# A change to a kernel

A Trainium2 kernel in raw Bass. Each change is traced through the code before it is run; then its result is given, and at the end why.

## The inputs

From the reference program:

~~~python
kernel_name = 'mk_adaln_d1_jaxref_r8_0e0a1a'
~~~

The reference program's inputs, by name, type and shape:

~~~text
L0_attn_hidden_states: float32 [32, 256, 128]
L0_attn_w_q: float32 [32, 128]
L0_attn_w_k: float32 [32, 128]
L0_attn_w_v: float32 [32, 128]
L0_attn_w_o: float32 [128, 32]
L0_attn_gate: float32 [1]
L0_attn_memory: float32 [32, 32]
L0_attn_memory_norm: float32 [32]
L0_ffn_w_gate: float32 [8, 128]
L0_ffn_W1: float32 [8, 128, 512]
L0_ffn_b1: float32 [8, 512]
L0_ffn_W2: float32 [8, 512, 128]
L0_ffn_b2: float32 [8, 128]
L0_c: float32 [32, 128]
L0_wmod: float32 [128, 768]
~~~

## The kernel

This version passes the check below. Parts that the changes do not touch are left out, as marked.

~~~python
import concourse.bass as bass
from concourse import mybir
from contextlib import ExitStack
import numpy as np
def build_adaln_block(nc, A):
    f32, f16 = mybir.dt.float32, mybir.dt.float16
    i32, u32 = mybir.dt.int32, mybir.dt.uint32
    ALU, ACT, AX = mybir.AluOpType, mybir.ActivationFunctionType, mybir.AxisListType
    ds = bass.ds
    BATCH, SEQ, D = 32, 256, 128
    DM = 32
    E, FF = 8, 512
    TOK = 128
    TILES = BATCH * SEQ // TOK
    PAIRS = BATCH // 2
    PT = 4
    W = D + 1
    LN_EPS, CLIP = 1e-5, 1e-6
    GPAIRS = (4, 4, 4, 4)
    GROUPS = len(GPAIRS)
    PAIRS_TO = [sum(GPAIRS[:g + 1]) for g in range(GROUPS)]
    GT = tuple(n * PT for n in GPAIRS)
    G0 = tuple(PT * n - m for n, m in zip(PAIRS_TO, GT))
    GTM = max(GT)
    NB = E * (E - 1) // 2
    CAP = TILES * TOK + TOK
    BLOCKS = TILES + NB - 1
    NOWHERE = NB * CAP // TOK
    SLOT, SH = 2 * TOK, 2
    RING = 4
    SLOTS = (2 * BLOCKS + E) // SH
    LAG = 2 * RING
    BODY = 2 * RING
    TURNS = SLOTS // BODY
    CH = 4
    CHUNKS = TILES // CH
    YRING = 8
    LN1 = (0, 2 * PT, 6 * PT, TILES)
    NORMS = [0] + [n // PT for n in LN1[1:-1]]
    EARLY = 2
    LOOPED = 4
    ZS = 8
    ZEROS = -(-BLOCKS // ZS)
    KB = FF // 128
    ctx = ExitStack()
    with ctx:
        def sb(name, shape, dt):
            return ctx.enter_context(nc.sbuf_tensor(name, shape, dt))
        def pb(name, shape, dt):
            return ctx.enter_context(nc.psum_tensor(name, shape, dt))
        def sem(name):
            return ctx.enter_context(nc.semaphore(name))
        X = sb("X", [128, TILES * D], f32)
        GA = sb("GA", [128, BATCH * D], f32)
        ROW = sb("ROW", [128, TILES * 2 * D], f16)
# ... lines 56 to 73 left out
        MEMO = sb("MEMO", [4 * DM, PAIRS, W], f32)
        MR = sb("MR", [4 * DM, 2, W], f32)
# ... lines 76 to 84 left out
        ATT = sb("ATT", [128, 8 * PT * D], f32)
        def attention(n, m=1):
            return ATT[:, n * PT * D:(n + m) * PT * D]
        XN, HT = (attention(n, 2).rearrange("p (b c) -> p b c", b=2) for n in (0, 2))
        T1, XN2, H2T = (attention(n) for n in (4, 6, 7))
        RL = sb("RL", [128, SEQ], f32)
        EX = sb("EX", [128, SEQ], f32)
        SIG = sb("SIG", [128, 2, SEQ], f32)
        KT = sb("KT", [128, 2, SEQ], f32)
        VP = sb("VP", [128, 2, PT, W], f32)
        AM = sb("AM", [128, 2, 3 * TOK], f32)
        DN = sb("DN", [128, 8], f32)
        RC = sb("RC", [128, 8], f32)
# ... lines 98 to 100 left out
        HH = sb("HH", [128, PT * TOK], f16)
        HL = sb("HL", [128, PT * TOK], f16)
        identh = sb("identh", [128, 128], f16)
        wgh = sb("wgh", [128, 2 * E], f16)
        LGT = sb("LGT", [128, TILES * E], f32)
        RT = sb("RT", [128, 7, GTM * E], f32)
        RB = sb("RB", [128, 3, GTM * NB], f32)
        RS = sb("RS", [128, 15, GTM], f32)
        OH = sb("OH", [128, GTM * NB], f16)
        CW = sb("CW", [128, TILES, 2], f32)
        PID = sb("PID", [128, TILES], f32)
        PLACE = sb("PLACE", [128, TILES], f32)
        POSX = sb("POSX", [128, TILES], u32)
        POSY = sb("POSY", [128, TILES], u32)
# ... lines 115 to 118 left out
        QUANT = sb("QUANT", [128, NB, 3], f32)
        GRID = sb("GRID", [128, E, E, 3], f32)
        INC = sb("INC", [128, 6, E * E], f32)
        HIT = sb("HIT", [128, 4, 2, E * E], f32)
# ... lines 123 to 127 left out
        VAL = sb("VAL", [128, 4, 2], f32)
        EXPT = sb("EXPT", [1, TOK], i32)
        LOADS = sb("LOADS", [1, SH * TOK], i32)
        STORES = sb("STORES", [1, SH * TOK], i32)
        PADS = sb("PADS", [1, NB], i32)
# ... lines 133 to 135 left out
        notfirst = sb("notfirst", [128, GTM * NB], f32)
        upper = sb("upper", [128, 128], f16)
        onesh = sb("onesh", [128, 128], f16)
        WST = sb("WST", [128, 2, E * FF], f32)
        W1S, W2S = (WST[:, n, :].bitcast(f16) for n in range(2))
        WT = sb("WT", [128, 2 * FF], f32)
        WS = ROW[:].bitcast(f32)[:, TILES * D - FF:]
        YG = ROW[:].bitcast(f32)
        b1T = sb("b1T", [128, E * KB], f32)
        b2B = sb("b2B", [128, E * D], f32)
        w_bound = sb("w_bound", [128, 4], f32)
        w_bound_all = sb("w_bound_all", [128, 4], f32)
        f_scales = sb("f_scales", [128, 20], f32)
        zero = sb("zero", [128, 2 * D], f32)
        flag = sb("flag", [1, CHUNKS], f32)
        XT = WT[:].bitcast(f16).rearrange("p (r c) -> p r c", r=4)
        G = attention(0, 4).rearrange("p (r c) -> p r c", r=2)
        GH, GL = (attention(n, 2).bitcast(f16).rearrange("p (r c) -> p r c", r=2) for n in (4, 6))
        YR = VP[:].rearrange("p a b c -> p (a b c)")[:, 0:RING * SH * D].rearrange("p (r c) -> p r c", r=RING)
# ... lines 155 to 162 left out
        xbuf = nc.dram_tensor("pair_rows", [NB * CAP + TOK, 2 * D], f16).ap()
        ybuf = nc.dram_tensor("pair_out", [(BLOCKS + SH * SLOTS + 1) * TOK, 2 * D], f32).ap()
        gsc = nc.dram_tensor("gate_rows", [BATCH, 2 * D], f32).ap()
# ... lines 166 to 172 left out
        mod_mm, prep_mm, ga_mm, memo_ready, fold_ready = (sem("mod_mm"), sem("prep_mm"), sem("ga_mm"), sem("memo_ready"),
                                                            sem("fold_ready"))
        mod_ready, gr_ready, w_ready = sem("mod_ready"), sem("gr_ready"), sem("w_ready")
        ln1_var, ln1_ln, ln1_exp, ln1_ready = sem("ln1_var"), sem("ln1_ln"), sem("ln1_exp"), sem("ln1_ready")
        mr_in = [sem(f"mr_in{j}") for j in range(2)]
        bnd_ready, bnd_all, wb_ready, wb_all = sem("bnd_ready"), sem("bnd_all"), sem("wb_ready"), sem("wb_all")
        ws_scaled, ws_own, ws_high, ws_ready = sem("ws_scaled"), sem("ws_own"), sem("ws_high"), sem("ws_ready")
        xn_ready, xn_turned, hT_ready = sem("xn_ready"), sem("xn_turned"), sem("hT_ready")
        qk_done, rl_link, er_ready, sig_ready, kt_ready = (sem("qk_done"), sem("rl_link"), sem("er_ready"),
                                                           sem("sig_ready"), sem("kt_ready"))
        v_done, vp_ready, sc_done, av_done = sem("v_done"), sem("vp_ready"), sem("sc_done"), sem("av_done")
        am_ready, am_side, mem_done = sem("am_ready"), sem("am_side"), sem("mem_done")
        rc_link, rc_ready, t1_ready, t2_ready = sem("rc_link"), sem("rc_ready"), sem("t1_ready"), sem("t2_ready")
# ... lines 186 to 201 left out
        block = ctx.enter_context(nc.Block())
        def ge(eng, s, v):
            if isinstance(v, int) and v <= 0:
                return
            eng.wait_ge(s, v)
        def links(eng, s, base):
            n = [0]
            def link(ins):
                n[0] += 1
                ins.then_inc(s, 1)
                eng.wait_ge(s, base + n[0])
            return link
        def steps(eng, step, route, after={}, first_loop={}, last=lambda: None):
            for p in range(-1, 4):
                step(p, p % 2, p // 2)
                after.get(p, lambda: None)()
            for first, end, kind, g in ((0, 1, first_loop, 0), (1, 2, first_loop, None), (2, 3, {}, 1), (3, 5, {}, 2)):
                with eng.Fori(first, end) as n:
                    for k in range(2):
                        step(2 * n + 4 + k, k, n + 2, **kind)
                if g is not None:
                    route(g)
            for p in range(PAIRS - 2, PAIRS + 2):
                step(p, p % 2, p // 2)
            last()
            route(GROUPS - 1)
        def ffn_loop(eng, stages):
            offsets = [d for d, _, needs in stages if needs]
            held = [eng.alloc_register(f"expert{k}") for k in range(BODY)]
            free = max(2, -min(offsets))
            def fetch(n, lo):
                count = RING
                if isinstance(n, int):
                    count = min(count, SLOTS - BODY * n - lo)
                if count > 0:
                    eng.load(held[lo:lo + count], EXPT[0:1, ds(BODY * n + lo, count)])
            def turn(n, steps=BODY):
                static = isinstance(n, int)
                for k in range(steps):
                    if k == free:
                        fetch(n, RING)
                    if k == RING + free:
                        fetch(n + 1, 0)
                    for d, run, needs in stages:
                        t, m = BODY * n + k + d, (k + d) // RING
                        if not static or 0 <= t < SLOTS:
                            run(t, (k + d) % RING, 2 * n + m,
                                eng.snap(held[(k + d) % BODY], min_val=0, max_val=E - 1) if needs else None)
            fetch(0, 0)
            turn(0)
            with eng.Fori(1, TURNS) as n:
                turn(n)
            turn(TURNS, SLOTS - TURNS * BODY - min(d for d, _, _ in stages))
        def bisect(bounds, x):
            return sum(b <= x for b in bounds)
        def stored(k, slots):
            return len(range(k, slots, RING))
        def has(p):
            return not isinstance(p, int) or 0 <= p < PAIRS
        def product(kind, b, t, lo=0):
            o = (2 * kind + b) * 512 + t * W
            return psA[:, o + lo:o + W]
        LOCAL, MEMORY = 0, 1
        @block.sync
        def _(sp):
# ... lines 267 to 286 left out
            sp.dma_start(b1T[:], A["b1T"]).then_inc(w_in, 16)
            sp.dma_start(b2B[:], A["b2"].rearrange("(o e) d -> o (e d)", o=1).broadcast_to([128, E * D])).then_inc(w_in, 16)
            xrows = xbuf.rearrange("(n r) d -> n r d", r=TOK)
            yrows = ybuf.rearrange("r (s d) -> (r s) d", s=SH)
            taken = [sp.alloc_register(f"block{k}") for k in range(SH * RING)]
            given = [sp.alloc_register(f"rows{k}") for k in range(SH * RING)]
            def load(n, k):
                t = RING * n + k
                ge(sp, up_done, t - RING + 1)
                for h in range(SH):
                    b = sp.snap(taken[SH * k + h], min_val=0, max_val=NOWHERE)
                    sp.dma_start_transpose(XT[:, k, h * SLOT:(h + 1) * SLOT].rearrange("p (c r) -> p c r", c=2),
                                           xrows[b]).then_inc(xt_in[k], 16)
            def store(n, k):
                t = RING * n + k
                sp.wait_ge(y_ready, t + 1)
                for h in range(SH):
                    r = sp.snap(given[SH * k + h], min_val=0, max_val=SH * TOK * (BLOCKS + SH * SLOTS))
                    sp.dma_start(yrows[ds(r, SH * TOK), :].rearrange("(p s) d -> p s d", s=SH)[:, 0, :],
                                 YR[:, k, h * D:(h + 1) * D]).then_inc(y_out[k], 16)
# ... lines 307 to 313 left out
                    sp.load(given, STORES[0:1, ds(SH * RING * (n - LAG // RING), SH * RING)])
                for k in range(RING):
                    if k in loads:
                        load(n, k)
                    if k in stores:
                        store(n - LAG // RING, k)
            def clear(n):
                if n < ZEROS:
                    a, b = n * ZS, min((n + 1) * ZS, BLOCKS)
                    rows = ybuf[a * TOK:b * TOK, :].rearrange("(t p) d -> p t d", p=128)
                    sp.dma_start(rows, zero[:].rearrange("p (o d) -> p o d", o=1).broadcast_to([128, b - a, 2 * D])
                                 ).then_inc(zeroed, 16)
            sp.wait_ge(zero_ready, 1)
            blank = zero[:].bitcast(f16)[:, 0:2 * D]
            sp.dma_start(xrows[NOWHERE], blank).then_inc(nowhere_in, 16)
            for p in range(LOOPED, PAIRS):
                sp.wait_ge(fold_ready, p - EARLY + 1)
                if p > LOOPED + 1:
                    sp.wait_ge(mem_done, p - 1)
                sp.dma_start(MR[:, p % 2, :], MEMO[:, p, :]).then_inc(mr_in[p % 2], 16)
                clear(p - LOOPED)
            sp.wait_ge(ws_ready, 2 * E + 4)
            sp.wait_ge(v_done, PAIRS)
            sp.dma_start(GA[:].rearrange("p (b d) -> p b d", d=D),
                         gsc[:, D:2 * D].rearrange("(o b) d -> o b d", o=1).broadcast_to([128, BATCH, D])).then_inc(gb_in, 16)
            sp.wait_ge(pads_ready, 1)
            for p in range(0, NB, RING):
                sp.load(taken[0:RING], PADS[0:1, p:p + RING])
                for k in range(RING):
                    r = sp.snap(taken[k], min_val=0, max_val=NB * CAP - TOK)
                    sp.dma_start(xbuf[ds(r, TOK), :], blank).then_inc(padded, 16)
            sp.wait_ge(table_ready, 1)
            sp.wait_ge(zeroed, 16 * ZEROS)
            sp.wait_ge(nowhere_in, 16)
            sp.wait_ge(scattered, 16 * TILES)
            sp.wait_ge(padded, 16 * NB)
            ring(0)
# ... lines 351 to 356 left out
            with sp.Fori(0, CHUNKS) as c:
                sp.wait_ge(mixed, c + 1)
                sp.dma_start(outv[c], X[:, ds(c * CH * D, CH * D)].rearrange("p (t d) -> p t d", d=D)).then_inc(out_done, 16)
            sp.wait_ge(out_done, 16 * CHUNKS)
            for k in range(RING):
                sp.wait_ge(y_out[k], 16 * SH * stored(k, SLOTS))
        @block.gpsimd
        def _(pool):
            nc.gpsimd.memset(ones[:], 1.0).then_inc(ones_ready, 1)
            nc.gpsimd.memset(ident[:], 0.0).then_inc(ones_ready, 1)
            nc.gpsimd.memset(mask[:], 1.0).then_inc(ones_ready, 1)
            pool.wait_ge(ones_ready, 3)
            nc.gpsimd.affine_select(out=ident[:], in_=ident[:], compare_op=ALU.not_equal, fill=1.0, base=0,
                                    pattern=[[-1, 128]], channel_multiplier=1).then_inc(const_ready, 1)
            nc.gpsimd.affine_select(out=mask[:], in_=mask[:], compare_op=ALU.is_ge, fill=0.0, base=0,
                                    pattern=[[1, TOK]], channel_multiplier=-1).then_inc(const_ready, 1)
            nc.gpsimd.memset(VP[:, :, :, 0:1], 1.0).then_inc(const_ready, 1)
            pool.wait_ge(const_ready, 3)
            nc.gpsimd.tensor_copy(identh[:], ident[:]).then_inc(const_ready, 1)
            nc.gpsimd.memset(MEMO[:], 0.0).then_inc(const_ready, 1)
            nc.gpsimd.memset(zero[:], 0.0).then_inc(zero_ready, 1)
            nc.gpsimd.memset(onesh[:], 1.0).then_inc(iota_done, 1)
            nc.gpsimd.memset(upper[:], 1.0).then_inc(iota_done, 1)
            nc.gpsimd.memset(notfirst[:], 1.0).then_inc(iota_done, 1)
            io = iotaf[:].bitcast(i32)
            lists = ((iota_e, GTM * E, [[0, GTM], [1, E]], 0, 0), (iota_b, NB, [[1, NB]], 1 - NB, 0), (base, NB, [[CAP, NB]], 0, 0),
                     (fill, NB, [[CAP, NB]], 0, 0), (place_u, SH, [[1, SH]], 0, SH))
            for n, (t, size, pattern, low, up) in enumerate(lists):
                if n:
                    pool.wait_ge(iota_done, 3 + 2 * n)
                nc.gpsimd.iota(io[:, 0:size], pattern=pattern, base=low, channel_multiplier=up).then_inc(iota_done, 1)
                pool.wait_ge(iota_done, 4 + 2 * n)
                nc.gpsimd.tensor_copy(t[:], io[:, 0:size]).then_inc(iota_done, 1)
            nc.gpsimd.memset(GRID[:], 0.0).then_inc(grid_const, 1)
            nc.gpsimd.memset(side[:], 1.0).then_inc(grid_const, 1)
            nc.gpsimd.memset(later[:], 1.0).then_inc(grid_const, 1)
            pool.wait_ge(grid_const, 3)
            grid = lambda t: t[:].rearrange("p (e f) -> p e f", f=E)
            nc.gpsimd.affine_select(out=grid(side), in_=grid(side), compare_op=ALU.is_gt, fill=0.0, base=0,
# ... lines 396 to 401 left out
            nc.gpsimd.affine_select(out=nf, in_=nf, compare_op=ALU.is_gt, fill=0.0, base=0,
                                    pattern=[[0, NB], [1, GTM]], channel_multiplier=0).then_inc(route_const, 1)
            pool.wait_ge(bnd_ready, 1)
            nc.gpsimd.partition_all_reduce(bound_all[:, 0:3], bound[:, 0:3], 128, bass.bass_isa.ReduceOp.max).then_inc(bnd_all, 1)
            pool.wait_ge(bnd_all, 1)
            pool.wait_ge(ga_in, 16)
            pool.wait_ge(w_ready, 1)
            for p in range(EARLY, PAIRS):
                ge(pool, fold_ready, p - EARLY)
                for b in range(2):
                    h = slice(b * 64, b * 64 + DM)
                    nc.gpsimd.tensor_tensor(MEMO[h, p, 1:W], GA[h, (2 * p + b) * D:(2 * p + b + 1) * D], memo[h, :],
                                            ALU.mult).then_inc(memo_ready, 1)
                pool.wait_ge(memo_ready, 2 * (p - EARLY + 1))
                pair = GA[:, 2 * p * D:2 * (p + 1) * D].rearrange("p (b d) -> p b d", b=2)
                nc.gpsimd.tensor_tensor(pair, pair, wvo[:].rearrange("p (o d) -> p o d", o=1).broadcast_to([128, 2, D]),
                                        ALU.mult).then_inc(fold_ready, 1)
            pool.wait_ge(wb_ready, 1)
            nc.gpsimd.partition_all_reduce(w_bound_all[:, 0:3], w_bound[:, 0:3], 128, bass.bass_isa.ReduceOp.max).then_inc(wb_all, 1)
            pool.wait_ge(ws_ready, 1)
            for c in range(2 * E):
                w = WST[:, c // E, c % E * FF:(c % E + 1) * FF]
                parts = w.bitcast(f16)
                if c % 2:
                    wt = WS
                    nc.gpsimd.tensor_tensor(wt, w, f_scales[:, c // E:c // E + 1].broadcast_to([128, FF]),
                                            ALU.mult).then_inc(ws_own, 1)
                    pool.wait_ge(ws_own, c // 2 + 1)
                else:
                    wt = WT[:, c // 2 % 2 * FF:(c // 2 % 2 + 1) * FF]
                    pool.wait_ge(ws_scaled, c // 2 + 1)
                nc.gpsimd.tensor_copy(parts[:, 0:FF], wt).then_inc(ws_high, 1)
                pool.wait_ge(ws_high, c + 1)
                nc.gpsimd.tensor_tensor(parts[:, FF:2 * FF], wt, parts[:, 0:FF], ALU.subtract).then_inc(ws_ready, 1)
                pool.wait_ge(ws_ready, c + 5)
            def scatter(g):
                pool.wait_ge(pos_ready, g + 1)
                pool.wait_ge(row_ready, PAIRS_TO[g])
                for t in range(G0[g], G0[g] + GT[g]):
                    nc.gpsimd.indirect_dma_start(
                        xbuf, bass.IndirectOffsetOnAxis(ap=POSX[:, t:t + 1], axis=0),
                        ROW[:, t * 2 * D:(t + 1) * 2 * D], None).then_inc(scattered, 16)
            def gather(c):
                if c >= YRING:
                    pool.wait_ge(mixed, c - YRING + 1)
                for t in range(CH):
                    o, i = ((c % YRING) * CH + t) * 2 * D, c * CH + t
                    nc.gpsimd.indirect_dma_start(
                        YG[:, o:o + 2 * D], None, ybuf[0:BLOCKS * TOK, :],
                        bass.IndirectOffsetOnAxis(ap=POSY[:, i:i + 1], axis=0)).then_inc(gathered[c % 2], 16)
            def landed(c):
                pool.wait_ge(gathered[c % 2], 16 * CH * (c // 2 + 1))
                nc.gpsimd.memset(flag[:, c:c + 1], 0.0).then_inc(rows_in, 1)
            pool.wait_ge(nowhere_in, 16)
            for g in range(GROUPS):
                scatter(g)
            pool.wait_ge(scattered, 16 * TILES)
            pool.wait_ge(posy_ready, 1)
            for k in range(RING):
                pool.wait_ge(y_out[k], 16 * SH * stored(k, SLOTS))
            for c in range(CHUNKS):
                gather(c)
# ... lines 464 to 467 left out
        def _(act):
            nc.scalar.preload_act_table_set("natural_log_exp_and_others")
            act.wait_ge(c_in, 16)
            nc.scalar.activation(c_den[:], cT[:], ACT.Exp, scale=-1.0).then_inc(c_exp, 1)
            act.wait_ge(small_in, 16 * 7)
            nc.scalar.activation(gate_terms[:, 0:1], gate[:], ACT.Exp, scale=-1.0).then_inc(g_exp, 1)
            def scale_weights(n, k):
                c = 8 * n + 2 * k
                ge(act, ws_ready, c + 1)
                nc.scalar.activation(WT[:, k % 2 * FF:(k % 2 + 1) * FF], WST[:].rearrange("p n c -> p (n c)")[:, ds(c * FF, FF)],
                                     ACT.Copy, scale=f_scales[:, ds(n, 1)]).then_inc(ws_scaled, 1)
            def rows(s):
                ge(act, parts_turned, s + 1)
                nc.scalar.activation(ROW[:, ds(s * PT * 2 * D, PT * 2 * D)], psH[:].bitcast(f16), ACT.Copy).then_inc(row_ready, 1)
            def first_norm(n):
                a, b = LN1[n:n + 2]
                act.wait_ge(ln1_var, n + 1)
                nc.scalar.activation(ln1_scratch[:, a:b], ln1_scratch[:, 2 * TILES + a:2 * TILES + b], ACT.Ln).then_inc(ln1_ln, 1)
                act.wait_ge(ln1_ln, n + 1)
                nc.scalar.activation(rstd1[:, a:b], ln1_scratch[:, a:b], ACT.Exp, scale=-0.5).then_inc(ln1_exp, 1)
            first_norm(0)
            def step(p, j, half, weights=False):
                q, r = p - 1, p - 2
                if has(r):
                    ge(act, var_ready, r + 1)
                    nc.scalar.activation(rstd2[:, 1, :], rstd2[:, 0, :], ACT.Ln).then_inc(ln2_ln, 1)
                    ge(act, ln2_ln, r + 1)
                    nc.scalar.activation(rstd2[:, 2, :], rstd2[:, 1, :], ACT.Exp, scale=-0.5).then_inc(ln2_exp, 1)
                if has(p - 3):
                    rows(p - 3)
                if has(p):
                    ge(act, qk_done, p + 1)
                    ge(act, sig_ready, p)
                    nc.scalar.activation(RL[:], psQK[:, 0:SEQ], ACT.Relu, scale=-1.0).then_inc(rl_link, 1)
                    ge(act, rl_link, p + 1)
                    nc.scalar.activation(EX[:], RL[:], ACT.Exp, scale=-1.0).then_inc(er_ready, 1)
                if has(q):
                    ge(act, am_ready, q + 1)
                    nc.scalar.activation(AM[:, :, TOK:SEQ], psS.rearrange("p (b c) -> p b c", b=2)[:, :, TOK:SEQ],
                                         ACT.Copy).then_inc(am_side, 1)
                if has(r):
                    ge(act, xn2_turned, r + 1)
# ... lines 510 to 518 left out
                    ge(act, parts_turned, r)
                    nc.scalar.activation(HH[:], H2T[:], ACT.Copy).then_inc(hi_ready, 1)
                if has(p + 1):
                    if isinstance(p, int) and p + 1 in NORMS:
# ... lines 523 to 529 left out
                if has(p):
                    ge(act, sig_ready, p + 1)
                    for b in range(2):
                        last = nc.scalar.activation(KT[b * 64:b * 64 + DM, j, :], SIG[b * 64 + DM:b * 64 + 64, j, :],
                                                    ACT.Copy)
                    last.then_inc(kt_ready, 1)
                if weights:
                    scale_weights(half - 2, 2 * j)
                if has(p):
                    ge(act, v_done, p + 1)
                    ge(act, av_done, p - 1)
                    if isinstance(p, int) and p == 0:
                        act.wait_ge(const_ready, 4)
                    nc.scalar.activation(VP[:, j, :, 1:W], psV[:].rearrange("p (t d) -> p t d", d=D),
                                         ACT.Copy).then_inc(vp_ready, 1)
                if has(p + 1):
                    if isinstance(p, int) and p == -1:
                        act.wait_ge(mod_ready, 1)
                    ge(act, xn_turned, p + 2)
                    ge(act, v_done, p)
                    for b in range(2):
                        last = nc.scalar.activation(
                            HT[:, 1 - j, b * SEQ:(b + 1) * SEQ], psX[:, b * SEQ:(b + 1) * SEQ], ACT.Identity,
                            bias=modT[:, ds(2 * (p + 1) + b, 1)], scale=modT[:, ds(BATCH + 2 * (p + 1) + b, 1)])
                    last.then_inc(hT_ready, 1)
                if weights:
                    scale_weights(half - 2, 2 * j + 1)
            def route(g):
                ge(act, z_ready, g + 1)
                nc.scalar.activation(RT[:, 1, :], RT[:, 0, :], ACT.Exp).then_inc(ez_ready, 1)
            def last_rows():
                act.wait_ge(ws_ready, 2 * E + 4)
                rows(PAIRS - 1)
            steps(act, step, route, {0: lambda: first_norm(1), 1: lambda: first_norm(2), 3: lambda: act.wait_ge(ln1_ready, 3)},
                  first_loop={"weights": True}, last=last_rows)
            def gelu(t, k, n, e):
                ge(act, up_done, t + 1)
                ge(act, glow_ready, t - 1)
                for m in range(KB):
                    last = nc.scalar.activation(G[:, k % 2, m * SLOT:(m + 1) * SLOT],
                                                psU[k % 2][m // 2][:, m % 2 * SLOT:(m % 2 + 1) * SLOT],
                                                ACT.Gelu, bias=b1T[:, ds(e * KB + m, 1)], scale=f_scales[:, 2:3])
                last.then_inc(g_ready, 1)
            act.wait_ge(ws_ready, 2 * E + 4)
            act.wait_ge(table_ready, 1)
            ffn_loop(act, ((0, gelu, True),))
        TOP, TINY = 2.0 ** 14, 2.0 ** -40
        def pow2(link, out, x):
            link(nc.vector.tensor_scalar(out.bitcast(i32), x.bitcast(i32), 0x7F800000, None, ALU.bitwise_and))
        @block.vector
        def _(dve):
# ... lines 581 to 586 left out
            def moments(link, sv, mean, d, v):
                link(nc.vector.tensor_tensor(mean, sv[:, 1, :], sv[:, 4, :], ALU.add))
                link(nc.vector.tensor_tensor(d, sv[:, 1, :], sv[:, 4, :], ALU.subtract))
                link(nc.vector.tensor_tensor(v, sv[:, 2, :], sv[:, 5, :], ALU.add))
                link(nc.vector.tensor_scalar(mean, mean, 0.5, None, ALU.mult))
                link(nc.vector.scalar_tensor_tensor(out=d, in0=d, scalar=0.25, in1=d, op0=ALU.mult, op1=ALU.mult))
                link(nc.vector.tensor_scalar(v, v, 1.0 / D, LN_EPS, ALU.mult, ALU.add))
                return nc.vector.tensor_tensor(v, v, d, ALU.add)
            def newton(link, y, v, a):
                link(nc.vector.scalar_tensor_tensor(out=a, in0=y, scalar=-0.5, in1=v, op0=ALU.mult, op1=ALU.mult))
                link(nc.vector.tensor_tensor(a, a, y, ALU.mult))
                return nc.vector.scalar_tensor_tensor(out=y, in0=a, scalar=1.5, in1=y, op0=ALU.add, op1=ALU.mult)
            def statistics(n):
                a, b = LN1[n:n + 2]
                for t in range(a, b):
                    if t % 8 == 0:
                        dve.wait_ge(x_in[t // 8], 16)
                    last = nc.vector.bn_stats(stats1[:, t * 6:t * 6 + 6], X[:, t * D:t * D + D])
                link(last)
                sv = stats1[:, 6 * a:6 * b].rearrange("p (t k) -> p k t", k=6)
                moments(link, sv, mean1[:, a:b], m[1][:, a:b], m[2][:, a:b]).then_inc(ln1_var, 1)
            def refine(n):
                a, b = LN1[n:n + 2]
                dve.wait_ge(ln1_exp, n + 1)
                link(newton(link, rstd1[:, a:b], m[2][:, a:b], m[3][:, a:b]))
                nc.vector.scalar_tensor_tensor(out=shift1[:, a:b], in0=mean1[:, a:b], scalar=-1.0, in1=rstd1[:, a:b],
                                               op0=ALU.mult, op1=ALU.mult).then_inc(ln1_ready, 1)
# ... lines 614 to 617 left out
            nc.vector.tensor_reduce(bound[:, 0:1], modT[:, 3 * BATCH:4 * BATCH], AX.X, ALU.max,
                                    apply_absolute_value=True).then_inc(mod_ready, 1)
            nc.vector.tensor_reduce(bound[:, 1:2], modT[:, 4 * BATCH:5 * BATCH], AX.X, ALU.max,
                                    apply_absolute_value=True)
# ... lines 622 to 630 left out
            dve.wait_ge(prep_mm, 1)
            nc.vector.tensor_reduce(bound[:, 2:3], wgT[:], AX.X, ALU.max, apply_absolute_value=True).then_inc(bnd_ready, 1)
            dve.wait_ge(g_exp, 1)
            link(nc.vector.tensor_scalar(gate_terms[:, 0:1], gate_terms[:, 0:1], 1.0, None, ALU.add))
# ... lines 635 to 648 left out
                last = nc.vector.tensor_tensor(
                    MEMO[h, 0:EARLY, 1:W], psH[h, 0:2 * EARLY * D].rearrange("p (n b d) -> p b n d", b=2, d=D)[:, b],
                    memo[h, :].rearrange("p (o d) -> p o d", o=1).broadcast_to([DM, EARLY, D]), ALU.mult)
            last.then_inc(w_ready, 1)
            def norm(out, x, mean, rstd):
                return nc.vector.tensor_scalar(out, x, mean, rstd, ALU.subtract, ALU.mult)
            def step(p, j, half):
                q, r = p - 1, p - 2
                dens = psA[:].rearrange("p (k c) -> p k c", k=4)[:, :, 0:W + 1:W]
                def inverse(kind, n):
                    d, c = (t[:, 4 * kind:4 * kind + 4] for t in (DN, RC))
                    nc.vector.tensor_scalar(d.rearrange("p (k t) -> p k t", k=2), dens[:, 2 * kind:2 * kind + 2], CLIP, None,
                                            ALU.max).then_inc(rc_link, 1)
                    ge(dve, rc_link, n)
                    nc.vector.reciprocal(c, d).then_inc(rc_ready, 1)
                    ge(dve, rc_ready, n)
# ... lines 665 to 696 left out
                if has(r):
                    ge(dve, hi_ready, r + 1)
                    nc.vector.tensor_tensor(HL[:], H2T[:], HH[:], ALU.subtract).then_inc(lo_ready, 1)
                if has(q):
                    ge(dve, av_done, q + 1)
# ... lines 702 to 715 left out
                    ge(dve, stats_link, q + 1)
                    nc.vector.tensor_scalar(rstd2[:, 0, :], meanvar2[:, :, 1], LN_EPS, None, ALU.add).then_inc(var_ready, 1)
                if has(r):
                    ge(dve, lg_done, r + 1)
                    nc.vector.tensor_scalar(LGT[:, ds(r * PT * E, PT * E)], psQK[:, SEQ:SEQ + PT * E], x_scales[:, 4:5], None,
                                            ALU.mult).then_inc(lgt_ready, 1)
            route_link = links(dve, route_step, 0)
            def route(g):
                link = route_link
                gt, first, n = GT[g], G0[g], GT[g] * E
                flat = lambda k: RT[:, k, 0:n]
                te = lambda k: flat(k).rearrange("p (t e) -> p t e", e=E)
                row = lambda k: RS[:, k, 0:gt]
                wide = lambda k: row(k).rearrange("p (t o) -> p t o", o=1).broadcast_to([128, gt, E])
                tb = lambda ap: ap[:, 0:gt * NB].rearrange("p (t b) -> p t b", b=NB)
                bt = lambda ap: ap[:, 0:gt * NB].rearrange("p (b t) -> p b t", t=gt)
                turned = lambda ap: ap[:, 0:gt * NB].rearrange("p (b t) -> p t b", t=gt)
                tt, ts, stt = nc.vector.tensor_tensor, nc.vector.tensor_scalar, nc.vector.scalar_tensor_tensor
                lg = LGT[:, first * E:(first + gt) * E].rearrange("p (t e) -> p t e", e=E)
                dve.wait_ge(lgt_ready, PAIRS_TO[g])
                dve.wait_ge(route_const, 2)
                link(nc.vector.tensor_reduce(row(0), lg, AX.X, ALU.max))
                tt(te(0), lg, wide(0), ALU.subtract).then_inc(z_ready, 1)
                ge(dve, ez_ready, g + 1)
                nc.vector.tensor_reduce(row(1), te(1), AX.X, ALU.add)
                def best(src, top, first_of, mask_=None):
                    link(nc.vector.tensor_reduce(row(top), te(src), AX.X, ALU.max))
                    link(tt(te(4), te(src), wide(top), ALU.is_equal))
                    link(stt(out=flat(5), in0=flat(4), scalar=-float(E), in1=iota_e[:, 0:n], op0=ALU.mult, op1=ALU.add))
                    link(nc.vector.tensor_reduce(row(first_of), te(5), AX.X, ALU.min))
                    if mask_ is not None:
                        link(tt(te(mask_), te(5), wide(first_of), ALU.is_equal))
                best(1, 3, 5, 2)
                nc.vector.reciprocal(row(2), row(1))
                link(stt(out=flat(6), in0=flat(2), scalar=-2.0, in1=flat(1), op0=ALU.mult, op1=ALU.add))
                best(6, 4, 6)
                tt(row(7), row(5), row(6), ALU.min)
                tt(row(8), row(5), row(6), ALU.max)
                tt(row(9), row(5), row(6), ALU.is_lt)
                link(tt(row(10), row(3), row(4), ALU.subtract))
                stt(out=row(11), in0=row(7), scalar=3.0, in1=row(7), op0=ALU.add, op1=ALU.mult)
                link(tt(row(12), row(9), row(10), ALU.mult))
                pid = PID[:, first:first + gt]
                tt(row(13), row(12), row(4), ALU.add)
                tt(row(14), row(3), row(12), ALU.subtract)
                link(stt(out=pid, in0=row(11), scalar=-0.5, in1=row(8), op0=ALU.mult, op1=ALU.add))
                tt(tb(OH), pid.rearrange("p (t o) -> p t o", o=1).broadcast_to([128, gt, NB]),
                   iota_b[:].rearrange("p (o b) -> p o b", o=1).broadcast_to([128, gt, NB]), ALU.is_equal).then_inc(choice_ready, 1)
                for k in range(2):
                    tt(CW[:, first:first + gt, k], row(13 + k), row(2), ALU.mult)
                ge(dve, rank_done, g + 1)
                a, b, c = (RB[:, k, :] for k in range(3))
                link(nc.vector.tensor_copy(bt(a), psH[:, 0:gt * NB].rearrange("p (t b) -> p b t", b=NB)))
                link(nc.vector.tensor_tensor_scan(b[:, 0:gt * NB], notfirst[:, 0:gt * NB], a[:, 0:gt * NB], 0.0, ALU.mult, ALU.add))
                link(tt(a[:, 0:gt * NB], b[:, 0:gt * NB], a[:, 0:gt * NB], ALU.subtract))
                link(tt(bt(c), bt(a), fill[:].rearrange("p (b o) -> p b o", o=1).broadcast_to([128, NB, gt]), ALU.add))
                fill_o = fill[:].rearrange("p (b o) -> p b o", o=1)
                tt(fill_o, fill_o, bt(b)[:, :, gt - 1:gt], ALU.add)
                tt(tb(a), psV[:, 0:gt * NB].rearrange("p (t b) -> p t b", b=NB), turned(c), ALU.add).then_inc(rbase_link, 1)
                ge(dve, rbase_link, g + 1)
                link(tt(tb(b), tb(a), tb(OH), ALU.mult))
                link(nc.vector.tensor_reduce(PLACE[:, first:first + gt], tb(b), AX.X, ALU.add))
                nc.vector.tensor_copy(POSX[:, first:first + gt], PLACE[:, first:first + gt]).then_inc(pos_ready, 1)
            def tables():
                link = links(dve, table_step, 0)
# ... lines 781 to 849 left out
                last.then_inc(posy_ready, 1)
            def route_or_tables(g):
                route(g)
                if g == GROUPS - 1:
                    tables()
            def scales():
                dve.wait_ge(bnd_all, 1)
                link(nc.vector.scalar_tensor_tensor(out=x_scales[:, 1:2], in0=bound_all[:, 1:2], scalar=12.0, in1=bound_all[:, 0:1],
# ... lines 858 to 869 left out
                nc.vector.scalar_tensor_tensor(out=wgh[:, E:2 * E], in0=wgT[:], scalar=x_scales[:, 9:10], in1=wgh[:, 0:E],
                                               op0=ALU.mult, op1=ALU.subtract).then_inc(bnd_all, 1)
            def weight_bounds():
                dve.wait_ge(w_in, 64)
                for n in range(2):
                    nc.vector.tensor_reduce(w_bound[:, n:n + 1], WST[:, n, :], AX.X, ALU.max, apply_absolute_value=True)
                nc.vector.tensor_reduce(w_bound[:, 2:3], b1T[:], AX.X, ALU.max, apply_absolute_value=True).then_inc(wb_ready, 1)
            def weight_scales():
                dve.wait_ge(wb_all, 1)
                link(nc.vector.tensor_scalar(f_scales[:, 5:7], w_bound_all[:, 0:2], TINY, None, ALU.max))
# ... lines 880 to 888 left out
                nc.vector.scalar_tensor_tensor(out=f_scales[:, 4:5], in0=f_scales[:, 10:11], scalar=TOP ** -2, in1=f_scales[:, 11:12],
                                               op0=ALU.mult, op1=ALU.mult).then_inc(ws_ready, 4)
            def other_statistics():
                statistics(1)
                refine(1)
            def last_statistics():
                refine(2)
                weight_bounds()
            steps(dve, step, route_or_tables, {-1: scales, 0: other_statistics, 1: lambda: statistics(2), 2: last_statistics, 3: weight_scales})
            def split(t, k, n, e):
                ge(dve, g_ready, t + 1)
                ge(dve, down_done, t - 1)
                nc.vector.tensor_scalar(GH[:, k % 2, :], G[:, k % 2, :], f_scales[:, 3:4], None, ALU.mult).then_inc(ghigh_ready, 1)
                ge(dve, ghigh_ready, t + 1)
                nc.vector.scalar_tensor_tensor(out=GL[:, k % 2, :], in0=G[:, k % 2, :], scalar=f_scales[:, 3:4],
                                               in1=GH[:, k % 2, :], op0=ALU.mult, op1=ALU.subtract).then_inc(glow_ready, 1)
            def rows(t, k, n, e):
                ge(dve, down_done, t + 1)
                ge(dve, y_out[k], 16 * SH * n)
                halves = lambda ap: ap.rearrange("p (h d) -> p h d", h=SH)
                bias = b2B[:, ds(e * D, D)].rearrange("p (o d) -> p o d", o=1).broadcast_to([128, SH, D])
                nc.vector.scalar_tensor_tensor(out=halves(YR[:, k, :]), in0=halves(psD[k % 2][:, 0:SH * D]),
                                               scalar=f_scales[:, 4:5], in1=bias, op0=ALU.mult, op1=ALU.add).then_inc(y_ready, 1)
            def mix(c, place, part):
                y = YG[:, ds(place * 2 * CH * D, 2 * CH * D)].rearrange("p (t k d) -> p t k d", k=2, t=CH)
# ... lines 914 to 937 left out
        def _(pe):
# ... lines 939 to 949 left out
            mm(psV[:, D:2 * D], memT[:], woT[:], start=True, stop=True)
            mm(psV[:, 256:257], ones[0:DM, :], mn2[0:DM, :], start=True, stop=True).then_inc(prep_mm, 1)
            pe.wait_ge(const_ready, 4)
            pe.wait_ge(gr_ready, 1)
# ... lines 954 to 957 left out
            def step(p, j, half):
# ... lines 959 to 1022 left out
                if has(p):
# ... lines 1024 to 1032 left out
                    if not isinstance(p, int) or p >= LOOPED:
                        pe.wait_ge(mr_in[j], 16 * (half - LOOPED // 2 + 1))
                    elif p >= EARLY:
                        pe.wait_ge(memo_ready, 2 * (p - EARLY + 1))
# ... lines 1037 to 1040 left out
                    last.then_inc(mem_done, 1)
            def route(g):
                pe.wait_ge(choice_ready, g + 1)
                pe.wait_ge(vp_ready, min(PAIRS, PAIRS_TO[g] + 2))
                pe.wait_ge(row_ready, PAIRS_TO[g])
                n = GT[g] * NB
                mm(psV[:, 0:n], upper[:], OH[:, 0:n], start=True, stop=True)
                mm(psH[:, 0:n], onesh[:], OH[:, 0:n], start=True, stop=True).then_inc(rank_done, 1)
                pe.wait_ge(rbase_link, g + 1)
            steps(pe, step, route)
            def up(t, k, n, e):
                ge(pe, xt_in[k], 16 * SH * (n + 1))
                ge(pe, g_ready, t - 1)
                for m in range(KB):
                    o = psU[k % 2][m // 2][:, m % 2 * SLOT:(m % 2 + 1) * SLOT]
                    for c, (a, b) in enumerate(((0, 0), (0, 1), (1, 0))):
                        last = mm(o, W1S[:, ds(e * 2 * FF + a * FF + m * 128, 128)], XT[:, k, :].rearrange("p (h c r) -> p c h r", h=SH, c=2)[:, b],
                                  start=(c == 0), stop=(c == 2))
                last.then_inc(up_done, 1)
            def down(t, k, n, e):
                ge(pe, glow_ready, t + 1)
                ge(pe, y_ready, t - 1)
                for h in range(SH):
                    for m in range(KB):
                        i = m * SLOT + h * TOK
                        for c, (a, b) in enumerate(((GH, 0), (GH, 1), (GL, 0))):
                            last = mm(psD[k % 2][:, h * D:(h + 1) * D], a[:, k % 2, i:i + TOK],
                                      W2S[:, ds(e * 2 * FF + b * FF + m * D, D)],
                                      start=(m == 0 and c == 0), stop=(m == KB - 1 and c == 2))
                last.then_inc(down_done, 1)
            pe.wait_ge(ws_ready, 2 * E + 4)
            pe.wait_ge(lgt_ready, PAIRS)
            pe.wait_ge(row_ready, PAIRS)
            pe.wait_ge(t2_ready, PAIRS)
            pe.wait_ge(val_ready, 1)
            for h in range(SH):
                nc.tensor.transpose(psX[0:1, h * TOK:(h + 1) * TOK], VAL[:, 1, h:h + 1], ident[:])
# ... lines 1078 to 1081 left out
def kernel(**inputs):
# ... lines 1083 to 1101 left out
    A = {k: nc.dram_tensor("in_" + k, v.shape, mybir.dt.float32, kind="ExternalInput").ap() for k, v in arrays.items()}
    A["out"] = nc.dram_tensor("out", (8192, 128), mybir.dt.float32, kind="ExternalOutput").ap()
# ... lines 1104 to 1107 left out
~~~

## The check

Each version is built for the chip and then run in the instruction-level simulator with its race detector on. The run must end, and the outputs must be finite and agree with the reference within bounds. A version can fail by a data race, a semaphore race, a deadlock, NaN or inf, wrong values, a read of memory that it has not written, or a refusal by the build. The simulator fills memory that was never written with NaN and refuses most reads of bytes that still belong to an earlier tile. The race detector takes semaphore waits and drains, with what follows from them, as order. Queue order serves between TensorE's matmuls and transposes, except in the row-tile case below; on another engine it does not order a compute instruction's write after an earlier compute instruction's read, whatever the distance. It also counts as data races, when nothing orders them, two engines on one PSUM bank and 32-partition quadrant, reads included; two matmuls from different row tiles of one tiling mode into one bank and quadrant; and two Pool instructions in which different Q7 cores both read or both write the same 16 partitions, the cores being counted from each operand's start partition. A wait on an engine's compute instruction covers its earlier compute instructions. Most reads of SBUF or PSUM bytes last written under another tensor's name are refused, padding included.

## Change 1, to the kernel above

~~~diff
--- before.py
+++ after.py
@@ -139,7 +139,8 @@
         WST = sb("WST", [128, 2, E * FF], f32)
         W1S, W2S = (WST[:, n, :].bitcast(f16) for n in range(2))
         WT = sb("WT", [128, 2 * FF], f32)
-        WS = ROW[:].bitcast(f32)[:, TILES * D - FF:]
+        WP = WT[:].bitcast(f16).rearrange("p (i c) -> p i c", i=2)
+        WCHUNKS = WST[:].rearrange("p n c -> p (n c)")
         YG = ROW[:].bitcast(f32)
         b1T = sb("b1T", [128, E * KB], f32)
         b2B = sb("b2B", [128, E * D], f32)
@@ -176,7 +177,7 @@
         ln1_var, ln1_ln, ln1_exp, ln1_ready = sem("ln1_var"), sem("ln1_ln"), sem("ln1_exp"), sem("ln1_ready")
         mr_in = [sem(f"mr_in{j}") for j in range(2)]
         bnd_ready, bnd_all, wb_ready, wb_all = sem("bnd_ready"), sem("bnd_all"), sem("wb_ready"), sem("wb_all")
-        ws_scaled, ws_own, ws_high, ws_ready = sem("ws_scaled"), sem("ws_own"), sem("ws_high"), sem("ws_ready")
+        ws_ready, ws_high, ws_low, ws_moved = sem("ws_ready"), sem("ws_high"), sem("ws_low"), [sem(f"ws_moved{i}") for i in range(2)]
         xn_ready, xn_turned, hT_ready = sem("xn_ready"), sem("xn_turned"), sem("hT_ready")
         qk_done, rl_link, er_ready, sig_ready, kt_ready = (sem("qk_done"), sem("rl_link"), sem("er_ready"),
                                                            sem("sig_ready"), sem("kt_ready"))
@@ -211,14 +212,14 @@
                 ins.then_inc(s, 1)
                 eng.wait_ge(s, base + n[0])
             return link
-        def steps(eng, step, route, after={}, first_loop={}, last=lambda: None):
+        def steps(eng, step, route, after={}, weights=False, last=lambda: None):
             for p in range(-1, 4):
                 step(p, p % 2, p // 2)
                 after.get(p, lambda: None)()
-            for first, end, kind, g in ((0, 1, first_loop, 0), (1, 2, first_loop, None), (2, 3, {}, 1), (3, 5, {}, 2)):
+            for first, end, n_of, g in ((0, 1, 0, 0), (1, 2, 0, None), (2, 3, 1, 1), (3, 4, 1, None), (4, 5, None, 2)):
                 with eng.Fori(first, end) as n:
                     for k in range(2):
-                        step(2 * n + 4 + k, k, n + 2, **kind)
+                        step(2 * n + 4 + k, k, n + 2, **({"weights": n_of} if weights and n_of is not None else {}))
                 if g is not None:
                     route(g)
             for p in range(PAIRS - 2, PAIRS + 2):
@@ -317,6 +318,11 @@
                         load(n, k)
                     if k in stores:
                         store(n - LAG // RING, k)
+            def move(c):
+                if 0 <= c < 2 * E:
+                    for i in range(2):
+                        sp.wait_ge(ws_low, c + i + 1)
+                        sp.dma_start(WCHUNKS[:, (c + i) * FF:(c + i + 1) * FF], WT[:, i * FF:(i + 1) * FF]).then_inc(ws_moved[i], 16)
             def clear(n):
                 if n < ZEROS:
                     a, b = n * ZS, min((n + 1) * ZS, BLOCKS)
@@ -332,7 +338,9 @@
                     sp.wait_ge(mem_done, p - 1)
                 sp.dma_start(MR[:, p % 2, :], MEMO[:, p, :]).then_inc(mr_in[p % 2], 16)
                 clear(p - LOOPED)
-            sp.wait_ge(ws_ready, 2 * E + 4)
+                move(2 * (p - LOOPED - 1))
+            for i in range(2):
+                sp.wait_ge(ws_moved[i], 16 * (E + 1))
             sp.wait_ge(v_done, PAIRS)
             sp.dma_start(GA[:].rearrange("p (b d) -> p b d", d=D),
                          gsc[:, D:2 * D].rearrange("(o b) d -> o b d", o=1).broadcast_to([128, BATCH, D])).then_inc(gb_in, 16)
@@ -375,6 +383,8 @@
             nc.gpsimd.tensor_copy(identh[:], ident[:]).then_inc(const_ready, 1)
             nc.gpsimd.memset(MEMO[:], 0.0).then_inc(const_ready, 1)
             nc.gpsimd.memset(zero[:], 0.0).then_inc(zero_ready, 1)
+            for i in range(2):
+                nc.gpsimd.memset(WP[:, i, 0:1], 0.0).then_inc(ws_moved[i], 16)
             nc.gpsimd.memset(onesh[:], 1.0).then_inc(iota_done, 1)
             nc.gpsimd.memset(upper[:], 1.0).then_inc(iota_done, 1)
             nc.gpsimd.memset(notfirst[:], 1.0).then_inc(iota_done, 1)
@@ -418,22 +428,6 @@
                                         ALU.mult).then_inc(fold_ready, 1)
             pool.wait_ge(wb_ready, 1)
             nc.gpsimd.partition_all_reduce(w_bound_all[:, 0:3], w_bound[:, 0:3], 128, bass.bass_isa.ReduceOp.max).then_inc(wb_all, 1)
-            pool.wait_ge(ws_ready, 1)
-            for c in range(2 * E):
-                w = WST[:, c // E, c % E * FF:(c % E + 1) * FF]
-                parts = w.bitcast(f16)
-                if c % 2:
-                    wt = WS
-                    nc.gpsimd.tensor_tensor(wt, w, f_scales[:, c // E:c // E + 1].broadcast_to([128, FF]),
-                                            ALU.mult).then_inc(ws_own, 1)
-                    pool.wait_ge(ws_own, c // 2 + 1)
-                else:
-                    wt = WT[:, c // 2 % 2 * FF:(c // 2 % 2 + 1) * FF]
-                    pool.wait_ge(ws_scaled, c // 2 + 1)
-                nc.gpsimd.tensor_copy(parts[:, 0:FF], wt).then_inc(ws_high, 1)
-                pool.wait_ge(ws_high, c + 1)
-                nc.gpsimd.tensor_tensor(parts[:, FF:2 * FF], wt, parts[:, 0:FF], ALU.subtract).then_inc(ws_ready, 1)
-                pool.wait_ge(ws_ready, c + 5)
             def scatter(g):
                 pool.wait_ge(pos_ready, g + 1)
                 pool.wait_ge(row_ready, PAIRS_TO[g])
@@ -471,11 +465,12 @@
             nc.scalar.activation(c_den[:], cT[:], ACT.Exp, scale=-1.0).then_inc(c_exp, 1)
             act.wait_ge(small_in, 16 * 7)
             nc.scalar.activation(gate_terms[:, 0:1], gate[:], ACT.Exp, scale=-1.0).then_inc(g_exp, 1)
-            def scale_weights(n, k):
-                c = 8 * n + 2 * k
-                ge(act, ws_ready, c + 1)
-                nc.scalar.activation(WT[:, k % 2 * FF:(k % 2 + 1) * FF], WST[:].rearrange("p n c -> p (n c)")[:, ds(c * FF, FF)],
-                                     ACT.Copy, scale=f_scales[:, ds(n, 1)]).then_inc(ws_scaled, 1)
+            def weights_high(pair, n):
+                c = 2 * pair
+                for i in range(2):
+                    ge(act, ws_moved[i], 16 * (pair + 1))
+                    nc.scalar.activation(WP[:, i, 0:FF], WCHUNKS[:, ds((c + i) * FF, FF)], ACT.Copy,
+                                         scale=f_scales[:, n:n + 1]).then_inc(ws_high, 1)
             def rows(s):
                 ge(act, parts_turned, s + 1)
                 nc.scalar.activation(ROW[:, ds(s * PT * 2 * D, PT * 2 * D)], psH[:].bitcast(f16), ACT.Copy).then_inc(row_ready, 1)
@@ -486,7 +481,7 @@
                 act.wait_ge(ln1_ln, n + 1)
                 nc.scalar.activation(rstd1[:, a:b], ln1_scratch[:, a:b], ACT.Exp, scale=-0.5).then_inc(ln1_exp, 1)
             first_norm(0)
-            def step(p, j, half, weights=False):
+            def step(p, j, half, weights=None):
                 q, r = p - 1, p - 2
                 if has(r):
                     ge(act, var_ready, r + 1)
@@ -533,8 +528,9 @@
                         last = nc.scalar.activation(KT[b * 64:b * 64 + DM, j, :], SIG[b * 64 + DM:b * 64 + 64, j, :],
                                                     ACT.Copy)
                     last.then_inc(kt_ready, 1)
-                if weights:
-                    scale_weights(half - 2, 2 * j)
+                if weights is not None:
+                    act.wait_ge(ws_ready, 4)
+                    weights_high(2 * half - 4 + j, weights)
                 if has(p):
                     ge(act, v_done, p + 1)
                     ge(act, av_done, p - 1)
@@ -552,16 +548,13 @@
                             HT[:, 1 - j, b * SEQ:(b + 1) * SEQ], psX[:, b * SEQ:(b + 1) * SEQ], ACT.Identity,
                             bias=modT[:, ds(2 * (p + 1) + b, 1)], scale=modT[:, ds(BATCH + 2 * (p + 1) + b, 1)])
                     last.then_inc(hT_ready, 1)
-                if weights:
-                    scale_weights(half - 2, 2 * j + 1)
             def route(g):
                 ge(act, z_ready, g + 1)
                 nc.scalar.activation(RT[:, 1, :], RT[:, 0, :], ACT.Exp).then_inc(ez_ready, 1)
             def last_rows():
-                act.wait_ge(ws_ready, 2 * E + 4)
                 rows(PAIRS - 1)
             steps(act, step, route, {0: lambda: first_norm(1), 1: lambda: first_norm(2), 3: lambda: act.wait_ge(ln1_ready, 3)},
-                  first_loop={"weights": True}, last=last_rows)
+                  weights=True, last=last_rows)
             def gelu(t, k, n, e):
                 ge(act, up_done, t + 1)
                 ge(act, glow_ready, t - 1)
@@ -570,7 +563,6 @@
                                                 psU[k % 2][m // 2][:, m % 2 * SLOT:(m % 2 + 1) * SLOT],
                                                 ACT.Gelu, bias=b1T[:, ds(e * KB + m, 1)], scale=f_scales[:, 2:3])
                 last.then_inc(g_ready, 1)
-            act.wait_ge(ws_ready, 2 * E + 4)
             act.wait_ge(table_ready, 1)
             ffn_loop(act, ((0, gelu, True),))
         TOP, TINY = 2.0 ** 14, 2.0 ** -40
@@ -652,7 +644,13 @@
             last.then_inc(w_ready, 1)
             def norm(out, x, mean, rstd):
                 return nc.vector.tensor_scalar(out, x, mean, rstd, ALU.subtract, ALU.mult)
-            def step(p, j, half):
+            def weights_low(c, n):
+                for i in range(2):
+                    ge(dve, ws_high, c + i + 1)
+                    nc.vector.scalar_tensor_tensor(out=WP[:, i, FF:2 * FF], in0=WCHUNKS[:, ds((c + i) * FF, FF)],
+                                                   scalar=f_scales[:, n:n + 1], in1=WP[:, i, 0:FF], op0=ALU.mult,
+                                                   op1=ALU.subtract).then_inc(ws_low, 1)
+            def step(p, j, half, weights=None):
                 q, r = p - 1, p - 2
                 dens = psA[:].rearrange("p (k c) -> p k c", k=4)[:, :, 0:W + 1:W]
                 def inverse(kind, n):
@@ -719,6 +717,8 @@
                     ge(dve, lg_done, r + 1)
                     nc.vector.tensor_scalar(LGT[:, ds(r * PT * E, PT * E)], psQK[:, SEQ:SEQ + PT * E], x_scales[:, 4:5], None,
                                             ALU.mult).then_inc(lgt_ready, 1)
+                if weights is not None:
+                    weights_low(4 * half - 8 + 2 * j, weights)
             route_link = links(dve, route_step, 0)
             def route(g):
                 link = route_link
@@ -894,7 +894,7 @@
             def last_statistics():
                 refine(2)
                 weight_bounds()
-            steps(dve, step, route_or_tables, {-1: scales, 0: other_statistics, 1: lambda: statistics(2), 2: last_statistics, 3: weight_scales})
+            steps(dve, step, route_or_tables, {-1: scales, 0: other_statistics, 1: lambda: statistics(2), 2: last_statistics, 3: weight_scales}, weights=True)
             def split(t, k, n, e):
                 ge(dve, g_ready, t + 1)
                 ge(dve, down_done, t - 1)
@@ -1068,7 +1068,8 @@
                                       W2S[:, ds(e * 2 * FF + b * FF + m * D, D)],
                                       start=(m == 0 and c == 0), stop=(m == KB - 1 and c == 2))
                 last.then_inc(down_done, 1)
-            pe.wait_ge(ws_ready, 2 * E + 4)
+            for i in range(2):
+                pe.wait_ge(ws_moved[i], 16 * (E + 1))
             pe.wait_ge(lgt_ready, PAIRS)
             pe.wait_ge(row_ready, PAIRS)
             pe.wait_ge(t2_ready, PAIRS)
~~~

### Trace

1. The diff, hunk by hunk.
   - The `WS` view of `ROW` goes. `WP` (WT as f16, `i=2`, 1024 columns each) and `WCHUNKS` (WST flattened to 8192 f32 columns) come.
   - Semaphores `ws_scaled` and `ws_own` go; `ws_low` and `ws_moved[0..1]` come.
   - `steps` takes `weights`; the trip (3,5) splits into (3,4) and (4,5); an `n_of` column gives the scale index.
   - SP gains `move(c)`, a DMA from WT to WST, called inside the MR loop; its `ws_ready` wait becomes two `ws_moved` waits.
   - Pool gains two one-element memsets of `WP` adding 16 to `ws_moved[i]`, and loses its whole weight loop.
   - ScalarE: `scale_weights` becomes `weights_high`; the waits on `ws_ready` at `2 * E + 4` in `last_rows` and before the FFN go.
   - VectorE gains `weights_low` at the end of `step`.
   - PE waits on `ws_moved` in place of `ws_ready`.

2. Layout. Each `WP[:, i, :]` is 1024 f16, the same bytes as the 512 f32 of `WT[:, i*FF:(i+1)*FF]`. `move` sends these to `WCHUNKS[:, (c+i)*FF:...]`. In f16 terms the chunk is high in 0:512 and low in 512:1024. `up` reads `e * 2 * FF + a * FF`, with a=0 high and a=1 low, so the layout agrees. `down` uses the same form. Moving the pairs as f32 could look like NaN only if the top f16 had an all-ones exponent; the high and the low parts are both finite, so no such pattern arises.

3. Chunk coverage. ScalarE's pair is `2 * half - 4 + j` with half = n+2, that is 2n+j. For n=0 the pairs are 0 and 1, for n=1 2 and 3, for n=2 4 and 5, for n=3 6 and 7. VectorE's c is `4 * half - 8 + 2 * j` = 4n+2j: 0, 2, ..., 14. The two match. `n_of` is 0 for n=0,1 (chunks 0 to 7, W1) and 1 for n=2,3 (chunks 8 to 15, W2), which is the removed `c // E`. The last column end is 16*512 = 8192, the width of `WCHUNKS`.

4. SP moves. `move(2 * (p - LOOPED - 1))`: p=4 gives -2 and is skipped; p=5 gives 0; p=9 gives 8; p=12 gives 14; p=13 gives 16 and is skipped. Eight moves per i plus the memset give 9*16 = 144 = `16 * (E + 1)`. Both final waits can be met exactly.

5. Does the wait at `16 * (pair + 1)` admit different increments? Pair 0 needs 16, which only the Pool memset can supply: the first DMA on `ws_moved[0]` waits `ws_low` 1, which waits `ws_high` 1, which follows ScalarE's own wait at 16. Pair 1 needs 32, and the second DMA on that semaphore cannot be issued until ScalarE has passed 32. At most one DMA per semaphore is in flight, so the Trainium skill's warning about two DMAs sharing one is respected, and it is ordered.

6. The Trainium skill's DMA page also says a DMA semaphore must be 0 at first DMA use. Here it holds 16. The value is stable before the first DMA by the chain in step 5, and waits stay at multiples of 16. A compute increment other than 1 already exists in `.then_inc(ws_ready, 4)`. What the builder does with a semaphore shared by Pool and a DMA is not shown; this stays as a residual risk.

7. Buffer hazards, middle trip, pair 3 (c=6). ScalarE waits `ws_moved[0]` at 64, so pair 2's DMA has finished reading `WT`. That DMA waited `ws_low` 5, so VectorE had finished reading the old high half and writing the old low one. Overwriting high is ordered. VectorE then waits `ws_high` 7 before writing low; that increment comes after ScalarE's wait, so the DMA read of old low precedes it. The DMA write into chunk 6 waits `ws_low` 7: VectorE's read of the chunk is complete, and ScalarE's read came before `ws_high` 7. Closed.

8. First reads. ScalarE reads `f_scales` and `WST` after `act.wait_ge(ws_ready, 4)`. VectorE raises that at the end of `weight_scales`, after `dve.wait_ge(w_in, 64)` in `weight_bounds`, so the weights have landed. All WT bytes moved by DMA are written: 0:FF by ScalarE and FF:2FF by VectorE, both under WT's name.

9. Values. High is f16(w*scale), low is w*scale - high through `scalar_tensor_tensor` with `op0=ALU.mult, op1=ALU.subtract`. This is what the Pool code computed via an f32 intermediate. Operands are SBUF with f32, f16 and a [128,1] scalar, all from partition 0, the same form as `GL`. Legal.

10. Deadlock question: SP stalls in `move(0)` at p=5, before loading MR for p=6. `move(0)` needs the end of VectorE step 4. The last printed waits there are on `lg_done` for pair 2, `av_done` for pair 3 and `ws_high` 2. PE step 4 needs MR 4, already loaded; MR 5 is also issued before the move. In general the move of pair k, at SP p=k+5, needs VectorE step k+4, while the MR load it holds back is for step k+6.
   ScalarE step k+5 waits for that move before its `vp_ready` and `hT_ready`. VectorE step k+4 would have to depend on those later outputs to close a cycle; its printed waits reach only `hi_ready` and `lg_done` for r=k+2, work of q=k+3 and the `ws_high` counts of pair k, raised in ScalarE step k+4. SP's own wait `mem_done` at p-1 = k+4 covers PE steps 0 to k+3, which are earlier. Most of PE's and VectorE's `step` is left out, so this rests on the printed waits.

11. Same step, ScalarE against VectorE: `weights_high` in step p comes after `ge(act, sig_ready, p + 1)`, a mid-step VectorE product, while `weights_low` comes at the end of VectorE step p. VectorE waits forwards only. The wait for `ws_ready` in step 4 needs `weight_scales`, run after VectorE step 3; it needs `wb_all` from Pool, whose fold loop waits only on its own counts, `ga_in` and `w_ready`. No cycle.

12. The removed waits. `last_rows` guarded `WS` in `ROW`; nothing of the weights lives there now. Gelu's `f_scales[:, 2:3]` and `b1T` are covered by ScalarE's earlier `ws_ready` 4. SP's old wait also ordered the reload of `GA` behind Pool's fold; `ws_moved` at 144 implies `ws_ready`, hence `wb_all`, a Pool instruction after the fold loop, and SP waits `v_done` for PE. The `XT` loads overwrite WT only after SP's waits at 144, when all WT reads have landed. PE's waits at 144 cover all WST writes.

13. Any printed wait still above 4 on `ws_ready`? Those on SP, Pool, ScalarE (three) and PE are all rewritten or removed. None remains in printed lines.

14. The split loop. Routes still follow n=0 (g=0), n=2 (g=1) and n=4 (g=2) for all three users of `steps`. PE passes no `weights`, so its three-argument `step` is never given the keyword. ScalarE and VectorE both accept it.

15. Weighing. Coverage, counts, layout and both directions of buffer reuse agree. The riskiest new access is the DMA into `WST` from the `WT` staging shared by ScalarE and VectorE; `sp.wait_ge(ws_low, c + i + 1)` together with `ge(act, ws_moved[i], 16 * (pair + 1))` closes it. What is left is the seeded DMA semaphore and a cycle through unseen waits of `step`. The forecast is a pass.

Verdict before the run: it passes the check (chance of passing: 82 in 100).

### Result

The version passed the check.

## Why change 1 passed

A near version failed with a semaphore race:

~~~text
SemaphoreRace: Activation (I-1659) waits for semaphore $147 ws_moved >= 16, which can be met by SP (I-86) (incremented it to 16) and also by SP (I-88) (incremented it to 32): on hardware the wait may pass after either.
~~~

From that version to this one (the hunks that bear on the fault; 2 others are left out):

~~~diff
--- before.py
+++ after.py
@@ -178,5 +178,5 @@
         mr_in = [sem(f"mr_in{j}") for j in range(2)]
         bnd_ready, bnd_all, wb_ready, wb_all = sem("bnd_ready"), sem("bnd_all"), sem("wb_ready"), sem("wb_all")
-        ws_ready, ws_high, ws_low, ws_moved = sem("ws_ready"), sem("ws_high"), sem("ws_low"), sem("ws_moved")
+        ws_ready, ws_high, ws_low, ws_moved = sem("ws_ready"), sem("ws_high"), sem("ws_low"), [sem(f"ws_moved{i}") for i in range(2)]
         xn_ready, xn_turned, hT_ready = sem("xn_ready"), sem("xn_turned"), sem("hT_ready")
         qk_done, rl_link, er_ready, sig_ready, kt_ready = (sem("qk_done"), sem("rl_link"), sem("er_ready"),
@@ -323,5 +323,5 @@
                     for i in range(2):
                         sp.wait_ge(ws_low, c + i + 1)
-                        sp.dma_start(WCHUNKS[:, (c + i) * FF:(c + i + 1) * FF], WT[:, i * FF:(i + 1) * FF]).then_inc(ws_moved, 16)
+                        sp.dma_start(WCHUNKS[:, (c + i) * FF:(c + i + 1) * FF], WT[:, i * FF:(i + 1) * FF]).then_inc(ws_moved[i], 16)
             def clear(n):
                 if n < ZEROS:
@@ -383,4 +384,6 @@
             nc.gpsimd.memset(MEMO[:], 0.0).then_inc(const_ready, 1)
             nc.gpsimd.memset(zero[:], 0.0).then_inc(zero_ready, 1)
+            for i in range(2):
+                nc.gpsimd.memset(WP[:, i, 0:1], 0.0).then_inc(ws_moved[i], 16)
             nc.gpsimd.memset(onesh[:], 1.0).then_inc(iota_done, 1)
             nc.gpsimd.memset(upper[:], 1.0).then_inc(iota_done, 1)
@@ -463,7 +466,8 @@
             act.wait_ge(small_in, 16 * 7)
             nc.scalar.activation(gate_terms[:, 0:1], gate[:], ACT.Exp, scale=-1.0).then_inc(g_exp, 1)
-            def weights_high(c, n):
+            def weights_high(pair, n):
+                c = 2 * pair
                 for i in range(2):
-                    ge(act, ws_moved, 16 * (c + i - 1))
+                    ge(act, ws_moved[i], 16 * (pair + 1))
                     nc.scalar.activation(WP[:, i, 0:FF], WCHUNKS[:, ds((c + i) * FF, FF)], ACT.Copy,
                                          scale=f_scales[:, n:n + 1]).then_inc(ws_high, 1)
@@ -527,5 +531,5 @@
                 if weights is not None:
                     act.wait_ge(ws_ready, 4)
-                    weights_high(4 * half - 8 + 2 * j, weights)
+                    weights_high(2 * half - 4 + j, weights)
                 if has(p):
                     ge(act, v_done, p + 1)
~~~

The change is most exposed where two staging slots of `WT` are refilled while their DMAs into `WST` may still be reading. SP issues the second DMA of a pair after `sp.wait_ge(ws_low, c + i + 1)`. That orders it after VectorE's work, not after the first DMA's completion, so both can be in flight.

In the near version both DMAs raised one `ws_moved`, and ScalarE waited `16 * (c + i - 1)`. For c=2, i=0 that is 16, and the message says either of two SP instructions could meet it: one raising the semaphore to 16, the other to 32. A pass at 16 therefore did not prove that slot 0 had been read.

The passing version gives each slot its own semaphore and waits `16 * (pair + 1)` on `ws_moved[i]`. The Pool memset supplies the first 16. Slot 0's DMA of pair 1 needs `ws_low` 3, hence `ws_high` 3, which ScalarE raises only after passing 32. So one DMA per semaphore is in flight and each wait has one producer. The deciding rule is in the message: a wait must not be one that either of two increments can meet; the skill's DMA page advises one semaphore per in-flight slot.

The trace in hindsight. Step 5 decided it: it showed that the next DMA on `ws_moved[0]` cannot be issued before ScalarE has passed 32; step 7 gave the same order for the buffers, and step 4's total of 9*16 = 144 recounts. The result settles two doubts for the simulator only: the Pool-seeded semaphore of step 6 and the possible cycle of step 10, which leaned on left-out parts of `step`. The skill's DMA page still says a DMA semaphore must be 0 at first DMA use, while this one holds 16; that is not run on a chip.

To carry over. When a change stages data through several slots drained by DMAs that can overlap, check that each slot has its own semaphore, or that each wait on a shared one counts every DMA in flight on it, and that the next DMA on it that the wait does not count is ordered after that wait or after the completion of those it counts.
